# Fast path of the two-layer attention kernel: order of the weight factor slots, guarded ring fetches, deferred outer adds in the K/Q phase, and a rescheduled start-up

A Trainium2 kernel in Tile, reviewed for correctness before it was run.

## The reference

~~~python
import numpy as np
import jax
import jax.numpy as jnp
def _softmax(x, axis=-1):
    return jax.nn.softmax(x, axis=axis)
def _gelu(x):
    return jax.nn.gelu(x, approximate=True)
def _silu(x):
    return jax.nn.silu(x)
def _sigmoid(x):
    return jax.nn.sigmoid(x)
def _layernorm(x, axis=-1, eps=1e-5):
    m = jnp.mean(x, axis=axis, keepdims=True)
    v = jnp.var(x, axis=axis, keepdims=True)
    return (x - m) / jnp.sqrt(v + eps)
def _scatter_add(tgt, idx, src, axis=0):
    return tgt.at[idx].add(src)
def _segment_sum(src, seg, n):
    return jax.ops.segment_sum(src, seg, n)
kernel_name = 'mk_conv_seq_d2_conv_nchw512_64207e'
def setup_inputs(seed: int = 0):
    np.random.seed(seed)
    _w = jnp.asarray
    def _rec_inputs():
        import jax
        import jax.numpy as jnp
        _gk = jax.random.key(seed)
        x = -0.0002928 + 1 * jax.random.normal(jax.random.fold_in(_gk, 1), (8, 512, 32, 32), jnp.float32)
        return x
    x = _rec_inputs()
    def _L0_conv_setup():
        import jax, jax.numpy as jnp
        import numpy as np
        GROUPS = 8
        N_HEADS = 8
        EPS = 1e-05
        key = jax.random.key(seed)
        ks = jax.random.split(key, 3)
        B, C, H, W = (8, 512, 32, 32)
        x = jax.random.normal(ks[0], (B, C, H, W), dtype=jnp.float32)
        qkv_w = jax.random.normal(ks[1], (3 * C, C), dtype=jnp.float32) * (1.0 / np.sqrt(C))
        proj_w = jax.random.normal(ks[2], (C, C), dtype=jnp.float32) * (1.0 / np.sqrt(C))
        return {'x': x, 'norm_gamma': jnp.ones((C,), jnp.float32), 'norm_beta': jnp.zeros((C,), jnp.float32), 'qkv_w': qkv_w, 'qkv_b': jnp.zeros((3 * C,), jnp.float32), 'proj_w': proj_w, 'proj_b': jnp.zeros((C,), jnp.float32)}
    _L0_conv_all = _L0_conv_setup()
    _L0_conv_in = {k: v for k, v in _L0_conv_all.items() if k in ('norm_gamma', 'norm_beta', 'qkv_w', 'qkv_b', 'proj_w', 'proj_b', )}
    del _L0_conv_all
    def _L1_conv_setup():
        import jax, jax.numpy as jnp
        import numpy as np
        EPS = 1e-05
        GROUPS = 8
        NUM_HEADS = 8
        def _group_norm(x, w, b):
            B, C, H, W = x.shape
            xg = x.reshape(B, GROUPS, -1)
            mean = xg.mean(axis=-1, keepdims=True)
            var = xg.var(axis=-1, keepdims=True)
            xn = ((xg - mean) * jax.lax.rsqrt(var + EPS)).reshape(B, C, H, W)
            return xn * w[None, :, None, None] + b[None, :, None, None]
        key = jax.random.key(seed)
        ks = jax.random.split(key, 6)
        C = 512
        s = 1.0 / np.sqrt(C)
        return {'x': jax.random.normal(ks[0], (8, C, 32, 32), dtype=jnp.float32), 'gn_w': jnp.ones((C,), jnp.float32), 'gn_b': jnp.zeros((C,), jnp.float32), 'wq': jax.random.normal(ks[1], (C, C), jnp.float32) * s, 'bq': jnp.zeros((C,), jnp.float32), 'wk': jax.random.normal(ks[2], (C, C), jnp.float32) * s, 'bk': jnp.zeros((C,), jnp.float32), 'wv': jax.random.normal(ks[3], (C, C), jnp.float32) * s, 'bv': jnp.zeros((C,), jnp.float32), 'wp': jax.random.normal(ks[4], (C, C), jnp.float32) * s, 'bp': jnp.zeros((C,), jnp.float32)}
    _L1_conv_all = _L1_conv_setup()
    _L1_conv_in = {k: v for k, v in _L1_conv_all.items() if k in ('gn_w', 'gn_b', 'wq', 'bq', 'wk', 'bk', 'wv', 'bv', 'wp', 'bp', )}
    del _L1_conv_all
    return {
        "x": x,
        "L0_conv_norm_gamma": _L0_conv_in["norm_gamma"],
        "L0_conv_norm_beta": _L0_conv_in["norm_beta"],
        "L0_conv_qkv_w": _L0_conv_in["qkv_w"],
        "L0_conv_qkv_b": _L0_conv_in["qkv_b"],
        "L0_conv_proj_w": _L0_conv_in["proj_w"],
        "L0_conv_proj_b": _L0_conv_in["proj_b"],
        "L1_conv_gn_w": _L1_conv_in["gn_w"],
        "L1_conv_gn_b": _L1_conv_in["gn_b"],
        "L1_conv_wq": _L1_conv_in["wq"],
        "L1_conv_bq": _L1_conv_in["bq"],
        "L1_conv_wk": _L1_conv_in["wk"],
        "L1_conv_bk": _L1_conv_in["bk"],
        "L1_conv_wv": _L1_conv_in["wv"],
        "L1_conv_bv": _L1_conv_in["bv"],
        "L1_conv_wp": _L1_conv_in["wp"],
        "L1_conv_bp": _L1_conv_in["bp"],
    }
def reference(x, L0_conv_norm_gamma, L0_conv_norm_beta, L0_conv_qkv_w, L0_conv_qkv_b, L0_conv_proj_w, L0_conv_proj_b, L1_conv_gn_w, L1_conv_gn_b, L1_conv_wq, L1_conv_bq, L1_conv_wk, L1_conv_bk, L1_conv_wv, L1_conv_bv, L1_conv_wp, L1_conv_bp):
    import jax
    import jax.numpy as jnp
    def _L0_conv_ref(x, norm_gamma, norm_beta, qkv_w, qkv_b, proj_w, proj_b):
        import jax, jax.numpy as jnp
        import numpy as np
        GROUPS = 8
        N_HEADS = 8
        EPS = 1e-05
        B, C, H, W = x.shape
        nh = N_HEADS
        hd = C // nh
        scale = hd ** (-0.5)
        S = H * W
        xg = x.reshape(B, GROUPS, -1)
        mean = xg.mean(axis=-1, keepdims=True)
        var = xg.var(axis=-1, keepdims=True)
        xn = ((xg - mean) * jax.lax.rsqrt(var + EPS)).reshape(B, C, H, W)
        xn = xn * norm_gamma[None, :, None, None] + norm_beta[None, :, None, None]
        qkv = jnp.einsum('oc,bchw->bohw', qkv_w, xn) + qkv_b[None, :, None, None]
        qkv = qkv.reshape(B, 3, nh, hd, S)
        q, k, v = (qkv[:, 0], qkv[:, 1], qkv[:, 2])
        attn = jax.nn.softmax(jnp.einsum('bhds,bhdt->bhst', q, k) * scale, axis=-1)
        out = jnp.einsum('bhst,bhdt->bhds', attn, v).reshape(B, C, H, W)
        return x + jnp.einsum('oc,bchw->bohw', proj_w, out) + proj_b[None, :, None, None]
    def _L1_conv_ref(x, gn_w, gn_b, wq, bq, wk, bk, wv, bv, wp, bp):
        import jax, jax.numpy as jnp
        import numpy as np
        EPS = 1e-05
        GROUPS = 8
        NUM_HEADS = 8
        def _group_norm(x, w, b):
            B, C, H, W = x.shape
            xg = x.reshape(B, GROUPS, -1)
            mean = xg.mean(axis=-1, keepdims=True)
            var = xg.var(axis=-1, keepdims=True)
            xn = ((xg - mean) * jax.lax.rsqrt(var + EPS)).reshape(B, C, H, W)
            return xn * w[None, :, None, None] + b[None, :, None, None]
        B, C, H, W = x.shape
        n_heads = NUM_HEADS
        d = C // n_heads
        scale = 1.0 / np.sqrt(d)
        x_flat = x.reshape(B, C, H * W).transpose(0, 2, 1)
        xn = _group_norm(x, gn_w, gn_b).reshape(B, C, H * W).transpose(0, 2, 1)
        q = (xn @ wq.T + bq).reshape(B, H * W, n_heads, d)
        k = (xn @ wk.T + bk).reshape(B, H * W, n_heads, d)
        v = (xn @ wv.T + bv).reshape(B, H * W, n_heads, d)
        attn = jnp.einsum('bnhd,bmhd->bhnm', q, k) * scale
        attn = jax.nn.softmax(attn, axis=-1)
        out = jnp.einsum('bhnm,bmhd->bnhd', attn, v).reshape(B, H * W, C)
        out = out @ wp.T + bp
        out = out + x_flat
        return out.transpose(0, 2, 1).reshape(B, C, H, W)
    def _gn(v, G=32, eps=1e-5):
        B_, C_, H_, W_ = v.shape
        g = v.reshape(B_, G, C_ // G, H_, W_)
        m = jnp.mean(g, axis=(2, 3, 4), keepdims=True)
        s = jnp.var(g, axis=(2, 3, 4), keepdims=True)
        return ((g - m) / jnp.sqrt(s + eps)).reshape(v.shape)
    def _ln_c(v, eps=1e-6):
        m = jnp.mean(v, axis=1, keepdims=True)
        s = jnp.var(v, axis=1, keepdims=True)
        return (v - m) / jnp.sqrt(s + eps)
    def _ln_t(v, eps=1e-5):
        m = jnp.mean(v, axis=-1, keepdims=True)
        s = jnp.var(v, axis=-1, keepdims=True)
        return (v - m) / jnp.sqrt(s + eps)
    def _to_tokens(v):
        B_, C_, H_, W_ = v.shape
        return v.reshape(B_, C_, H_ * W_).transpose(0, 2, 1)
    def _from_tokens(t, like):
        B_, C_, H_, W_ = like.shape
        return t.transpose(0, 2, 1).reshape(B_, C_, H_, W_)
    x = _L0_conv_ref(x, L0_conv_norm_gamma, L0_conv_norm_beta, L0_conv_qkv_w, L0_conv_qkv_b, L0_conv_proj_w, L0_conv_proj_b)
    x = _L1_conv_ref(x, L1_conv_gn_w, L1_conv_gn_b, L1_conv_wq, L1_conv_bq, L1_conv_wk, L1_conv_bk, L1_conv_wv, L1_conv_bv, L1_conv_wp, L1_conv_bp)
    return x
~~~

## The kernel before

This version passed the check below.

Parts that the change does not touch are left out, as marked.

~~~python
from collections import deque
from contextlib import ExitStack
import concourse.bass as bass
import concourse.tile as tile
from concourse import mybir
from concourse._compat import with_exitstack
from concourse.masks import make_identity
F32 = mybir.dt.float32
I32 = mybir.dt.int32
AF = mybir.ActivationFunctionType
ALU = mybir.AluOpType
AX = mybir.AxisListType
ET = mybir.EngineType
PSUM = bass.MemoryType.PSUM
DRAM = bass.MemoryType.DRAM
P = 128
B, C, H, W = 8, 512, 32, 32
S = H * W
NH = 8
HD = C // NH
GROUPS = 8
EPS = 1e-5
SCALE = HD ** -0.5
NC = C // P
NT = S // P
HALF = S // 2
HP = NH // 2
NVEC = 6 * NC
GAMMA, BETA, BQ, BK, BP, BV = (i * NC for i in range(6))
SUM_LIMIT = 1e10
LEAD = 2
RP = 32
NQ = P // RP
CH = C // 2
A11, A12, A22, S1, S2, S3, S4 = range(7)
NW = 7
K, V, Q, O = range(4)
FACTOR = {1: A11, 2: A12, 3: S4, 4: A22, 5: S1, 6: S2, 7: S3}
ORDER = (1, 5, 6, 2, 7, 3, 4)
OUTER = (1, 2, 6, 5, 7, 3, 4)
QT = HALF // 2
RING = 8
class Env:
    def vec(self, layer, which, cc):
        at = layer * NVEC + which + cc
        return self.vec_sb[:, at : at + 1]
def make_constants(nc, const, env, vecs):
    env.vec_sb = const.tile([P, 2 * NVEC], F32, name="vec_sb")
    nc.sync.dma_start(env.vec_sb, vecs)
    gsize = C // GROUPS
    env.blk = const.tile([P, P], F32, name="blk")
    nc.gpsimd.memset(env.blk, 0.0)
    for g in range(P // gsize):
        sl = slice(g * gsize, (g + 1) * gsize)
        nc.gpsimd.memset(env.blk[sl, sl], 1.0 / gsize)
    env.neg_half = const.tile([P, NC], F32, name="neg_half")
    nc.gpsimd.memset(env.neg_half, -0.5)
@with_exitstack
def fast_path(
    ctx: ExitStack, tc: tile.TileContext, env: Env, x: bass.AP, wqkv: list, wp: list,
    out: bass.AP,
):
    nc = tc.nc
    xpool = ctx.enter_context(tc.tile_pool(name="xpool", bufs=2))
    acts = ctx.enter_context(tc.tile_pool(name="acts", bufs=1))
    epool = ctx.enter_context(tc.tile_pool(name="epool", bufs=LEAD + 2))
    apool = ctx.enter_context(tc.tile_pool(name="apool", bufs=2))
    small = ctx.enter_context(tc.tile_pool(name="small", bufs=2))
    dram = ctx.enter_context(tc.tile_pool(name="dram", bufs=2, space=DRAM))
    ring = ctx.enter_context(tc.tile_pool(name="ring", bufs=RING))
    wdram = ctx.enter_context(tc.tile_pool(name="wdram", bufs=1, space=DRAM))
    ps, turns = {}, [0]
    out_bias = acts.tile([P, 2, NC], F32, name="out_bias")
    bias_step = acts.tile([P, 2, 2, 2], F32, name="bias_step")
    lmax = acts.tile([RP, RP], F32, name="lmax")
    nc.gpsimd.memset(lmax, 1.0)
    rmax = acts.tile([RP, RP], F32, name="rmax")
    nc.gpsimd.memset(rmax, 1.0)
    jobs = [(b0 + i, layer) for b0 in range(0, B, 2) for layer in range(2) for i in range(2)]
    xs = {}
    todo = []
    clock = [0.0]
    def later(delay, fn):
        todo.append((clock[0] + delay, fn))
    def advance(us):
        clock[0] += us
# ... lines 87 to 90 left out
    def banks(half, use):
# ... lines 92 to 94 left out
        guard = tc.tile_pool(
            name=f"ps{half}_{turns[0]}", bufs=2 if use == "two" else 1, space=PSUM,
            side=("left", "right")[half], reuse_waits="tile",
        )
        ps[half] = (guard, guard.__enter__())
    def two_banks(tag, name):
        return ps[0 if tag == "sc" else 1][1].tile([P, 2, HALF], F32, tag=tag, name=name)
    def bank(half, tag, name):
        return ps[half][1].tile([P, HALF], F32, tag=tag, name=name)
    def raw_block(layer, which, i, j):
        if which == O:
            w, at = wp[layer], 0
        else:
            w, at = wqkv[layer], {Q: 0, K: C, V: 2 * C}[which]
        cols = slice(at + i * CH, at + (i + 1) * CH)
        return w[j * CH : (j + 1) * CH, cols].rearrange("(cc p) o -> p cc o", p=P)
    factors, deep = {}, {}
    def load_blocks(w, layer, which):
        for at, i, j in ((A11, 0, 0), (A12, 0, 1), (A22, 1, 1), (S3, 1, 0)):
            nc.sync.dma_start(w[:, at], raw_block(layer, which, i, j))
    def factor(w, part):
        if part == 0:
            nc.vector.tensor_add(w[:, S1], w[:, S3], w[:, A22])
        elif part == 1:
            nc.vector.tensor_sub(w[:, S2], w[:, S1], w[:, A11])
        elif part == 2:
            nc.vector.tensor_sub(w[:, S3], w[:, A11], w[:, S3])
        else:
            nc.vector.tensor_sub(w[:, S4], w[:, A12], w[:, S2])
    def store_factors(w, layer, which):
        keep = wdram.tile([P, NW, 2, CH], F32, name=f"keep_{which}_{layer}")
        nc.sync.dma_start(keep, w)
        factors[which, layer] = keep
    plan, held, raw = deque(), {}, set()
    def fetch():
        if not plan:
            return
        key = plan.popleft()
        n, which, o = key
        layer = jobs[n][1]
        w = ring.tile([P, NW, P], F32, tag="w", name=f"w_{which}_{n}_{o}")
        held[key] = w
        src = factors[which, layer][:, FACTOR[o]]
        if which in (V, O):
            nc.sync.dma_start(wide(w), src)
        elif (which, layer, o) in deep:
            nc.sync.dma_start(w, deep[which, layer, o])
        else:
            for at, i, j in ((A11, 0, 0), (A12, 0, 1), (A22, 1, 1), (S3, 1, 0)):
                nc.sync.dma_start(w[:, at], src[:, j, i * P : (i + 1) * P])
            raw.add(key)
    def prepare(key):
        if key not in raw:
            return
        raw.discard(key)
        n, which, o = key
        w = held[key]
        for part in range(4):
            factor(w, part)
        keep = wdram.tile([P, NW, P], F32, name=f"deep_{which}_{jobs[n][1]}_{o}")
        deep[which, jobs[n][1], o] = keep
        later(1.0, lambda: nc.sync.dma_start(keep, w))
    def used(key):
        del held[key]
        later(2.5, fetch)
    def wide(w):
        return w.rearrange("p a b -> p (a b)")[:, : 2 * CH].rearrange("p (cc o) -> p cc o", cc=2)
    def load_x(b):
        xs[b] = xpool.tile([P, NC, S], F32, tag="x", name=f"x_{b}")
        for cc in range(NC):
            nc.sync.dma_start(xs[b][:, cc, :], x[b, cc * P : (cc + 1) * P, :])
    def norm_steps(n, alone=False):
        b, layer = jobs[n]
        xt = xs[b]
        stats = small.tile([P, NC, 2, 6], F32, tag="stats", name=f"stats_{n}")
        mv = small.tile([P, NC, 2], F32, tag="mv", name=f"mv_{n}")
        dev = small.tile([P, NC], F32, tag="dev", name=f"dev_{n}")
        mean = small.tile([P, NC], F32, tag="mean", name=f"mean_{n}")
        var = small.tile([P, NC], F32, tag="var", name=f"var_{n}")
        mul = small.tile([P, NC], F32, tag="mul", name=f"mul_{n}")
        g0 = layer * NVEC + GAMMA
        def stat(cc):
            for sh in range(2):
                nc.vector.bn_stats(stats[:, cc, sh, :], xt[:, cc, sh * HALF : (sh + 1) * HALF])
            nc.vector.bn_aggr(mv[:, cc, :], stats[:, cc, :, :].rearrange("p s k -> p (s k)"))
        def group_mean(src, name):
            if alone:
                pm = bank(0, "z", name)
                nc.tensor.matmul(pm[:, :NC], env.blk, src, start=True, stop=True)
                return [(slice(0, P), pm[:, :NC])]
            pm = two_banks("sc", name)
            for h in range(2):
                r = slice(h * HD, (h + 1) * HD)
                nc.tensor.matmul(pm[r, h, :NC], env.blk[r, r], src[r], start=True, stop=True)
            return [(slice(h * HD, (h + 1) * HD), pm[h * HD : (h + 1) * HD, h, :NC]) for h in range(2)]
        def first():
# ... lines 191 to 195 left out
        def second():
            for r, pv in group_mean(dev, f"pvar_{n}"):
                nc.vector.tensor_scalar(var[r], pv, EPS, None, ALU.add)
            nc.gpsimd.tensor_tensor(var, var, env.neg_half, ALU.pow)
        def scale(cc):
            if cc == 0:
                nc.vector.tensor_mul(mul, var, env.vec_sb[:, g0 : g0 + NC])
                xn[0] = acts.tile([P, NC, S], F32, tag="xn", name=f"xn_{n}")
# ... lines 204 to 207 left out
        def shift(cc):
            nc.scalar.activation(
                xn[0][:, cc, :], xn[0][:, cc, :], AF.Identity, bias=env.vec(layer, BETA, cc)
            )
        reads = [lambda cc=cc: stat(cc) for cc in range(NC)]
        steps = [first, second]
        for cc in range(NC + 1):
            def both(cc=cc):
                if cc > 0:
                    shift(cc - 1)
                if cc < NC:
                    scale(cc)
            steps.append(both)
        return reads, steps
    xn, tx, to = [None], [None], [None]
    qt, kt, vt = [None], [None], [None]
    def combine(src, t, part):
        b11, b12 = src[:, 0:2, :HALF], src[:, 0:2, HALF:]
        b21, b22 = src[:, 2:4, :HALF], src[:, 2:4, HALF:]
        if part == 0:
            nc.vector.tensor_sub(t[:, 0], b12, b11)
        elif part == 1:
            nc.vector.tensor_sub(t[:, 1], b22, t[:, 0])
        elif part == 2:
            nc.vector.tensor_sub(b12, b22, b12)
        else:
            nc.vector.tensor_sub(t[:, 2], b21, t[:, 1])
    def right(src, t, o):
        if o in (4, 5, 6):
            return t[:, {5: 0, 6: 1, 4: 2}[o]]
        rows = 0 if o in (1, 7) else 2
        cols = slice(0, HALF) if o in (1, 2) else slice(HALF, S)
        return src[:, rows : rows + 2, cols]
    def inner_sums(part, direct):
        if direct:
            d = deep_x[0]
# ... lines 244 to 248 left out
        else:
# ... lines 250 to 253 left out
            def at(c):
                return d[:, c]
        if part == 0:
            nc.vector.tensor_sub(at(0), blk(0, 1), blk(0, 0))
        elif part == 1:
            nc.vector.tensor_sub(at(1), blk(1, 1), at(0))
        elif part == 2:
            nc.vector.tensor_sub(at(2), blk(1, 1), blk(0, 1))
        else:
            nc.vector.tensor_sub(at(3), blk(1, 0), at(1))
    def chain(product, put5, put, z, y, u, w):
        def step(o):
            product(o, {1: z, 5: w, 6: z, 2: y, 7: z, 3: u, 4: z}[o], o in (1, 5))
            if o == 1:
# ... lines 268 to 280 left out
        return step
    def half_phase(n, which, src, t, group, order):
        steps = []
        for i in range(2):
# ... lines 285 to 287 left out
        for o in order:
            key = (n, which, o)
            thunks.append(lambda o=o: (steps[0](o), advance(1.72)))
            def second(o=o, key=key):
                steps[1](o)
                if key in held:
                    used(key)
                advance(1.72)
            thunks.append(second)
        return thunks
    def v_phase(n, order, first=None):
        vt[0] = acts.tile([P, NT, C], F32, tag="v", name=f"v_{n}")
        dst, src = vt[0], xn[0]
        def group(i):
            s5 = epool.tile([P, 2, HALF], F32, tag="e", name=f"s5_{n}_{i}")[:, 0, :]
            def product(o, ps, start):
                w = first[:, FACTOR[o]] if first is not None else wide(held[n, V, o])
                r = right(src, tx[0], o)
                for ti in range(2):
                    t0 = (2 * i + ti) * P
                    for cc in range(2):
                        nc.tensor.matmul(
                            ps[:, ti * CH : (ti + 1) * CH], r[:, cc, t0 : t0 + P], w[:, cc, :],
                            start=(start and ti == 0 and cc == 0), stop=(cc == 1),
                            skip_group_check=True,
                        )
            def tokens(ps):
                return ps.rearrange("p (t c) -> p t c", t=2)
            def put(oh, sh, ps):
                t0 = sh * NT // 2 + 2 * i
                to_ = dst[:, t0 : t0 + 2, oh * CH : (oh + 1) * CH]
                if sh == 0:
                    nc.scalar.copy(to_, tokens(ps))
                else:
                    nc.vector.tensor_add(to_, tokens(ps), tokens(s5))
            return product, lambda ps: nc.scalar.copy(s5, ps), put
        return half_phase(n, V, src, tx, group, order)
    def proj_phase(n):
        b, layer = jobs[n]
        xt, src = xs[b], qt[0]
        def group(i):
            s5 = epool.tile([P, 2, HALF], F32, tag="e", name=f"s5o_{n}_{i}")
            def at(oh, sh):
                return xt[:, 2 * oh + i, sh * HALF : (sh + 1) * HALF]
            def product(o, ps, start):
                w = wide(held[n, O, o])
                r = right(src, to[0], o)
                for cc in range(2):
                    nc.tensor.matmul(
                        ps, w[:, cc, i * P : (i + 1) * P], r[:, cc, :],
                        start=(start and cc == 0), stop=(cc == 1), skip_group_check=True,
                    )
            def put5(ps):
                for oh in range(2):
                    nc.vector.tensor_add(s5[:, oh, :], ps, at(oh, 1))
            def put(oh, sh, ps):
                oc = 2 * oh + i
                more = s5[:, oh, :] if sh == 1 else at(oh, 0)
                nc.vector.scalar_tensor_tensor(
                    at(oh, sh), ps, out_bias[:, layer, oc : oc + 1], more, ALU.add, ALU.add
                )
                if layer == 1:
                    cols = slice(sh * HALF, (sh + 1) * HALF)
                    nc.sync.dma_start(out[b, oc * P : (oc + 1) * P, cols], at(oh, sh))
            return product, put5, put
        return half_phase(n, O, src, to, group, ORDER)
    def deep_phases(n):
        layer = jobs[n][1]
        dst = {}
        chains = [(K, o) for o in OUTER] + [(Q, o) for o in OUTER]
        tiles = {}
        def begin(c):
            which, o = chains[c]
            if o == OUTER[0]:
                name = "k" if which == K else "q"
                dst[which] = acts.tile([P, NC, S], F32, tag=name, name=f"{name}_{n}")
                (kt if which == K else qt)[0] = dst[which]
            if c + 2 < len(chains):
                prepare((n,) + chains[c + 2])
            e = epool.tile([P, 2, HALF], F32, tag="e", name=f"p_{n}_{c}")
            tiles[which, o] = e
            s5 = small.tile([P, QT], F32, tag="s5", name=f"s5_{n}_{c}", bufs=3)
# ... lines 370 to 382 left out
            }
            lhs = held[n, which, o]
            def bias(oo):
                if o in (1, 6, 7):
# ... lines 387 to 396 left out
            def put(oo, ph, ps):
                to_ = e[:, oo, ph * QT : (ph + 1) * QT]
                b = bias(oo)
                if ph == 0:
                    if b is None:
                        nc.scalar.copy(to_, ps)
                    else:
                        nc.scalar.activation(to_, ps, AF.Identity, bias=b)
                elif b is None:
                    nc.vector.tensor_add(to_, ps, s5)
                else:
                    nc.vector.scalar_tensor_tensor(to_, ps, b, s5, ALU.add, ALU.add)
            return chain(product, lambda ps: nc.scalar.copy(s5, ps), put, z, y, u, w)
        def end(c):
            which, o = chains[c]
            used((n, which, o))
            d = dst[which]
            def quarter(oh, sh):
                return d[:, 2 * oh : 2 * oh + 2, sh * HALF : (sh + 1) * HALF]
            def p(k):
                return tiles[which, k]
            if o == 2:
                nc.vector.tensor_add(quarter(0, 0), p(1), p(2))
            elif o == 6:
                nc.vector.tensor_add(p(6), p(6), p(1))
            elif o == 5:
                nc.vector.tensor_add(quarter(0, 1), p(6), p(5))
            elif o == 7:
                nc.vector.tensor_add(p(7), p(7), p(6))
                nc.vector.tensor_add(quarter(1, 1), p(7), p(5))
            elif o == 3:
                nc.vector.tensor_add(quarter(0, 1), quarter(0, 1), p(3))
            elif o == 4:
                nc.vector.tensor_add(quarter(1, 0), p(7), p(4))
        live = {}
        def thunk(c, j):
            def go():
                if j == 0:
                    live[c] = begin(c)
                live[c](ORDER[j])
                if j == 6:
                    end(c)
                advance(0.43)
            return go
        at = sorted((7 * c + 2 * j, c, j) for c in range(len(chains)) for j in range(7))
        return [thunk(c, j) for _, c, j in at]
    def plain_weights(n):
        layer = jobs[n][1]
        w = acts.tile([P, NC, C], F32, tag="deep", name="w_last")
        nc.sync.dma_start(w, wp[layer].rearrange("(cc p) o -> p cc o", p=P))
        return w
    def plain_proj(n, w):
        b, layer = jobs[n]
        xt = xs[b]
        for sh in range(2):
            cols = slice(sh * HALF, (sh + 1) * HALF)
            for oc in range(NC):
# ... lines 454 to 459 left out
                nc.vector.scalar_tensor_tensor(
                    xt[:, oc, cols], ps, out_bias[:, layer, oc : oc + 1], xt[:, oc, cols],
                    ALU.add, ALU.add,
                )
                nc.sync.dma_start(out[b, oc * P : (oc + 1) * P, cols], xt[:, oc, cols])
                advance(3.5)
    class Attention:
        def __init__(self, n):
            self.n, self.q, self.k, self.v = n, qt[0], kt[0], vt[0]
            if n + 1 == len(jobs):
                self.groups = [(hp, sh) for sh in range(2) for hp in range(HP)]
            else:
                self.groups = [(hp, sh) for hp in range(HP) for sh in range(2)]
            self.steps = [(g, kc) for g in range(len(self.groups)) for kc in range(NT)]
            self.es, self.acc, self.po = {}, {}, {}
        def scores(self, i):
# ... lines 476 to 480 left out
            for h in range(2):
                for j in range(2):
                    r = slice(j * HD, (j + 1) * HD)
                    k0 = kc * P + h * HD
                    nc.tensor.matmul(
                        sc[h * HD : (h + 1) * HD, j, :], k[r, hp, k0 : k0 + HD],
                        q[r, hp, sh * HALF : (sh + 1) * HALF], start=True, stop=True,
                    )
            e = epool.tile([P, 2, HALF], F32, tag="e", name=f"e_{n}_{i}")
            nc.scalar.activation(e, sc, AF.Exp, scale=SCALE)
            es[i] = e
            if kc == 1:
                acc[g] = apool.tile([P, 2, HALF], F32, tag="acc", name=f"acc_{n}_{g}")
# ... lines 494 to 512 left out
        def finish(self, g):
# ... lines 514 to 518 left out
            r = small.tile([P, RP], F32, tag="r", name=f"r_{n}_{g}")
            nc.vector.tensor_reduce(
                r, a.rearrange("p j (b e) -> p (j b) e", e=RP), AX.X, ALU.add,
                apply_transpose=True,
            )
            lr = small.tile([RP, NQ, RP], F32, tag="lr", name=f"lr_{n}_{g}")
            for i in range(NQ):
                nc.sync.dma_start(lr[:, i, :], r[i * RP : (i + 1) * RP, :])
            p = po.pop(g)
            px = apool.tile([P, HALF], F32, tag="px", name=f"px_{n}_{g}")
            nc.scalar.copy(px, p[:, 0, :])
            nc.vector.tensor_add(q[:, hp, cols], p[:, 1, :], px)
            rd = dram.tile([2, HALF], F32, tag="rd", name=f"rd_{n}_{g}")
            rb = apool.tile([P, HALF], F32, tag="rb", name=f"rb_{n}_{g}")
            def invert():
                lt = small.tile([RP, RP], F32, tag="lt", name=f"lt_{n}_{g}")
                ri = small.tile([RP, RP], F32, tag="ri", name=f"ri_{n}_{g}")
                rt = small.tile([RP, RP], F32, tag="rt", name=f"rt_{n}_{g}")
                nc.vector.tensor_reduce(lt, lr.rearrange("p a b -> p b a"), AX.X, ALU.add)
                nc.vector.reciprocal(ri, lt)
                nc.vector.transpose(rt, ri)
                nc.sync.dma_start(rd.rearrange("j (b e) -> (j b) e", e=RP), rt)
                nc.vector.tensor_max(lmax, lmax, lt)
                nc.vector.tensor_max(rmax, rmax, ri)
                for j in range(2):
                    nc.sync.dma_start(
                        rb[j * HD : (j + 1) * HD, :], rd[j : j + 1, :].to_broadcast([HD, HALF])
                    )
            def normalise():
                nc.vector.tensor_mul(q[:, hp, cols], q[:, hp, cols], rb)
            ends = g + 1 == len(groups)
            later(6.0 if ends else 7.6, invert)
            later(11.5 if ends else 14.6, normalise)
        def run(self, chores):
            steps = self.steps
            for i in range(2, len(steps) + LEAD):
                if i < len(steps):
                    self.scores(i)
                self.values(i - LEAD)
                g, kc = steps[i - LEAD]
                if kc == NT - 1:
                    self.finish(g)
# ... lines 561 to 564 left out
    def judge():
        nc.vector.tensor_max(lmax, lmax, rmax)
        worst = small.tile([RP, RP], F32, tag="worst", name="worst")
        nc.vector.tensor_copy(worst, lmax)
        nc.vector.tensor_reduce(worst[:, 0:1], lmax, AX.X, ALU.max)
        turned = small.tile([RP, RP], F32, tag="turned", name="turned")
        nc.vector.transpose(turned, worst)
        top = small.tile([1, 1], F32, tag="top", name="top")
        nc.vector.tensor_reduce(top, turned[0:1, :], AX.X, ALU.max)
        nc.vector.tensor_scalar(env.sound, top, SUM_LIMIT, None, ALU.is_le)
    def sums(n):
        def start():
            tx[0] = acts.tile([P, 3, 2, HALF], F32, tag="t", name=f"t_{n}")
            combine(xn[0], tx[0], 0)
        return [start] + [lambda part=part: combine(xn[0], tx[0], part) for part in (1, 2, 3)]
    def out_sums(n, src):
        def start():
            to[0] = acts.tile([P, 3, 2, HALF], F32, tag="k", name=f"to_{n}")
            combine(src, to[0], 0)
        later(12.6, start)
        for part in range(1, 4):
            later(12.6 + part * 1.7, lambda part=part: combine(src, to[0], part))
    def deep_sums(n, direct_at, other_at):
        def start():
            d = acts.tile([P, 4, 7, QT], F32, tag="deep", name=f"deep_{n}")
            deep_x[0], deep_t[0] = d[:, :, :4, :], d[:, :, 4:, :]
        later(direct_at - 0.1, start)
        for part in range(4):
            later(direct_at + 1.7 * part, lambda part=part: inner_sums(part, True))
            later(other_at + 1.7 * part, lambda part=part: inner_sums(part, False))
    def extend_plan(n):
        plan.extend((n, V, o) for o in ORDER)
        plan.extend((n - 1, O, o) for o in ORDER)
        plan.extend((n, which, o) for which in (K, Q) for o in OUTER)
    def first_blocks(w, layer, which, delay):
        for part in range(4):
            later(delay + 1.7 * part, lambda part=part: factor(w, part))
        later(delay + 6.0, lambda: store_factors(w, layer, which))
    def make_out_bias(w, layer):
        pb = two_banks("sc", f"pb_{layer}")
        for oc in range(NC):
            i, o0 = oc // 2, (oc % 2) * P
            for cc in range(NC):
                at = {(0, 0): A11, (0, 1): A12, (1, 0): S3, (1, 1): A22}[i, cc // 2]
                nc.tensor.matmul(
                    pb[:, 0, oc : oc + 1], w[:, at, cc % 2, o0 : o0 + P],
                    env.vec(layer, BV, cc), start=(cc == 0), stop=(cc == NC - 1),
                )
        a0 = layer * NVEC + BP
        nc.vector.tensor_add(out_bias[:, layer, :], pb[:, 0, :NC], env.vec_sb[:, a0 : a0 + NC])
    def first_factors(chores, which_layers):
        box = []
        def start():
            box.append(acts.tile([P, 2, NW, 2, CH], F32, tag="deep", name=f"raw_{len(factors)}"))
            for i, (which, layer) in enumerate(which_layers):
                load_blocks(box[0][:, i], layer, which)
        chores[3] = start
        at = 14
        for i, (which, layer) in enumerate(which_layers):
            if which == O:
                chores[at] = lambda i=i, layer=layer: make_out_bias(box[0][:, i], layer)
            for part in range(4):
                at += 4
                chores[at] = lambda i=i, part=part: factor(box[0][:, i], part)
            chores[at + 1] = lambda i=i, which=which, layer=layer: store_factors(
                box[0][:, i], layer, which
            )
# ... lines 632 to 641 left out
    v0 = acts.tile([P, NW, 2, CH], F32, tag="q", name="raw_v0")
    load_blocks(v0, 0, V)
    k0 = acts.tile([P, NW, 2, CH], F32, tag="k", name="raw_k0")
    load_blocks(k0, 0, K)
    load_x(1)
    for layer in range(2):
        for i, which in enumerate((BK, BQ)):
            a0 = layer * NVEC + which
            nc.gpsimd.tensor_sub(
                bias_step[:, layer, i, :], env.vec_sb[:, a0 : a0 + 2],
                env.vec_sb[:, a0 + 2 : a0 + 4],
            )
    reads, steps = norm_steps(0, alone=True)
    for step in reads + steps:
        step()
    t = sums(0)
    first = v_phase(0, (1, 2, 6, 5, 7, 3, 4), v0)
    for thunk in first[:4]:
        thunk()
    for step in (
        t[0], t[1], lambda: factor(v0, 0), lambda: factor(v0, 1), t[2], lambda: factor(v0, 2),
        lambda: factor(v0, 3), t[3],
    ):
        step()
    store_factors(v0, 0, V)
    first_blocks(k0, 0, K, 0.1)
    deep_sums(0, 7.0, 14.0)
    def second_blocks():
        q0 = acts.tile([P, NW, 2, CH], F32, tag="k", name="raw_q0")
        load_blocks(q0, 0, Q)
        first_blocks(q0, 0, Q, 6.0)
    def first_plan():
        plan.extend((0, K, o) for o in OUTER)
        for _ in range(len(OUTER)):
            fetch()
    def second_plan():
        plan.extend((0, Q, o) for o in OUTER)
        fetch()
    later(7.5, first_plan)
    later(9.0, second_blocks)
    for thunk in first[4:-1]:
        thunk()
    advance(0.0)
    rest = first[-1:]
    for n in range(-1, len(jobs)):
        last = n + 1 == len(jobs)
        if n >= 0:
            chores = {}
            if last:
                w = plain_weights(n)
            else:
                t = sums(n + 1)
                chores = dict(zip((4, 8, 12, 16), reads))
                chores.update(zip((24, 32, 36, 40, 44, 48, 52), steps))
                chores.update({56: t[0], 60: t[1]})
# ... lines 697 to 703 left out
                for i, fn in more.items():
                    while i in chores:
                        i += 1
                    chores[i] = fn
                chores[61] = lambda: (extend_plan(n + 1), [fetch() for _ in range(RING)])
            att.run(chores)
            banks(0, "one")
# ... lines 711 to 719 left out
            out_sums(n, qt[0])
            deep_sums(n + 1, 4.0, 27.0)
            for thunk in v_phase(n + 1, ORDER):
                thunk()
            proj = proj_phase(n)
            for thunk in proj[:-1]:
                thunk()
            rest = proj[-1:]
        both = deep_phases(n + 1)
        prepare((n + 1, K, OUTER[0]))
        prepare((n + 1, K, OUTER[1]))
        both[0]()
        rest[0]()
        if n >= 0 and jobs[n][1] == 1 and jobs[n][0] + 2 < B:
            load_x(jobs[n][0] + 2)
        reads = steps = []
        if n + 2 < len(jobs):
            reads, steps = norm_steps(n + 2)
            if jobs[n + 2][1] == 1:
                for i, step in enumerate(reads):
                    later(9.0 + 6.0 * i, step)
                reads = []
        for i, thunk in enumerate(both[1:-3]):
            if n < 0 and i == 14:
                second_plan()
            thunk()
        att_n = n + 1
        banks(0, "two")
        att = Attention(att_n)
        att.scores(0)
        both[-3]()
        att.scores(1)
        both[-2]()
        both[-1]()
        banks(1, "two")
    for half in (1, 0):
        ps.pop(half)[0].__exit__(None, None, None)
@with_exitstack
def general_path(
    ctx: ExitStack, tc: tile.TileContext, env: Env, x: bass.AP, wqkv: list, wp: list,
    bv: bass.AP, out: bass.AP,
):
    nc = tc.nc
    QB = 256
    QPB = QB // P
    const = ctx.enter_context(tc.tile_pool(name="gconst", bufs=1))
    xpool = ctx.enter_context(tc.tile_pool(name="gx", bufs=1))
    acts = ctx.enter_context(tc.tile_pool(name="gacts", bufs=1))
    ppool = ctx.enter_context(tc.tile_pool(name="gp", bufs=4))
    ptpool = ctx.enter_context(tc.tile_pool(name="gpt", bufs=2))
    small = ctx.enter_context(tc.tile_pool(name="gsmall", bufs=2))
    ps_sc = ctx.enter_context(tc.tile_pool(name="gps_sc", bufs=2, space=PSUM))
    ps_tp = ctx.enter_context(tc.tile_pool(name="gps_tp", bufs=2, space=PSUM))
    ps_acc = ctx.enter_context(tc.tile_pool(name="gps_acc", bufs=2, space=PSUM))
    ident = const.tile([P, P], F32, name="ident")
    make_identity(nc, ident)
    wqkv_sb = [const.tile([P, NC, 3 * C], F32, name=f"wqkv_sb{i}") for i in range(2)]
    wp_sb = [const.tile([P, NC, C], F32, name=f"wp_sb{i}") for i in range(2)]
    bv_sb = [const.tile([P, C], F32, name=f"bv_gb{i}") for i in range(2)]
    for i in range(2):
        nc.sync.dma_start(wqkv_sb[i], wqkv[i].rearrange("(cc p) o -> p cc o", p=P))
        nc.sync.dma_start(wp_sb[i], wp[i].rearrange("(cc p) o -> p cc o", p=P))
        nc.sync.dma_start(bv_sb[i], bv[i : i + 1, :].to_broadcast([P, C]))
    def group_norm(layer, xt):
        stats = small.tile([P, NC, 2, 6], F32, tag="stats", name=f"gstats{layer}")
        mv = small.tile([P, NC, 2], F32, tag="mv", name=f"gmv{layer}")
# ... lines 786 to 789 left out
        pm = ps_acc.tile([P, 512], F32, tag="acc", name=f"gpm{layer}")
        nc.tensor.matmul(pm[:, :NC], env.blk, mv[:, :, 0], start=True, stop=True)
        mean = small.tile([P, NC], F32, tag="mean", name=f"gmean{layer}")
        nc.vector.tensor_copy(mean, pm[:, :NC])
        dev = small.tile([P, NC], F32, tag="dev", name=f"gdev{layer}")
# ... lines 795 to 797 left out
        pv = ps_acc.tile([P, 512], F32, tag="acc", name=f"gpvar{layer}")
        nc.tensor.matmul(pv[:, :NC], env.blk, dev, start=True, stop=True)
        var = small.tile([P, NC], F32, tag="var", name=f"gvar{layer}")
        nc.vector.tensor_scalar(var, pv[:, :NC], EPS, None, ALU.add)
        nc.gpsimd.tensor_tensor(var, var, env.neg_half, ALU.pow)
        mul = small.tile([P, NC], F32, tag="mul", name=f"gmul{layer}")
        g0 = layer * NVEC + GAMMA
        nc.vector.tensor_mul(mul, var, env.vec_sb[:, g0 : g0 + NC])
        xn = acts.tile([P, NC, S], F32, tag="xn", name=f"gxn{layer}")
# ... lines 807 to 815 left out
    def projections(layer, xn):
        w = wqkv_sb[layer]
        q = acts.tile([P, NC, S], F32, tag="q", name=f"gq{layer}")
        k = acts.tile([P, NC, S], F32, tag="k", name=f"gk{layer}")
        v = acts.tile([P, NT, C], F32, tag="v", name=f"gv{layer}")
        for oc in range(NC):
            for which, dst, bias in ((0, q, BQ), (1, k, BK)):
                for sh in range(2):
                    cols = slice(sh * HALF, (sh + 1) * HALF)
                    o0 = which * C + oc * P
                    ps = ps_acc.tile([P, 512], F32, tag="acc", name=f"gpqk{layer}_{oc}_{which}_{sh}")
# ... lines 827 to 831 left out
                    if which == 0:
                        nc.vector.tensor_scalar(
                            dst[:, oc, cols], ps, env.vec(layer, bias, oc), SCALE, ALU.add, ALU.mult
                        )
                    else:
# ... lines 837 to 839 left out
        for t in range(NT):
            ps = ps_acc.tile([P, 512], F32, tag="acc", name=f"gpv{layer}_{t}")
# ... lines 842 to 848 left out
    def attention(layer, q, k, v):
        for hp in range(HP):
            for qb in range(S // QB):
                tag = f"{layer}_{hp}_{qb}"
                pT = [
                    ptpool.tile([P, NT, QB], F32, tag="pT", name=f"gpT{tag}_{j}") for j in range(2)
                ]
                for ql in range(QPB):
                    q0 = qb * QB + ql * P
                    for j in range(2):
                        rows = slice(j * HD, (j + 1) * HD)
                        sc = ps_sc.tile([P, S], F32, tag="sc", name=f"gsc{tag}_{ql}_{j}")
                        for sh in range(2):
                            cols = slice(sh * HALF, (sh + 1) * HALF)
                            nc.tensor.matmul(
                                sc[:, cols], q[rows, hp, q0 : q0 + P], k[rows, hp, cols],
                                start=True, stop=True,
                            )
                        nmax = small.tile([P, 1], F32, tag="nmax", name=f"gnmax{tag}_{ql}_{j}")
                        rsum = small.tile([P, 1], F32, tag="rsum", name=f"grsum{tag}_{ql}_{j}")
                        nc.vector.tensor_reduce(nmax, sc, AX.X, ALU.max, negate=True)
                        e = ppool.tile([P, S], F32, tag="e", name=f"ge{tag}_{ql}_{j}")
# ... lines 871 to 873 left out
                        for half in range(2):
                            tp = ps_tp.tile([P, 4, P], F32, tag="tp", name=f"gtp{tag}_{ql}_{j}_{half}")
# ... lines 876 to 881 left out
                po = ps_acc.tile([P, 512], F32, tag="acc", name=f"gpo{tag}")
# ... lines 883 to 890 left out
    def project_out(layer, o, xt):
        for oc in range(NC):
            for sh in range(2):
                cols = slice(sh * HALF, (sh + 1) * HALF)
                ps = ps_acc.tile([P, 512], F32, tag="acc", name=f"gpp{layer}_{oc}_{sh}")
# ... lines 896 to 903 left out
    with tc.For_i(0, B, 1) as b:
        xt = xpool.tile([P, NC, S], F32, tag="x", name="gxt")
# ... lines 906 to 922 left out
):
    nc = tc.nc
    env = Env()
    const = ctx.enter_context(tc.tile_pool(name="const", bufs=1))
    env.sound = const.tile([1, 1], I32, name="sound")
# ... lines 928 to 933 left out
def kernel(**inputs):
# ... lines 935 to 963 left out
    d = {
        name: nc.dram_tensor(name, v.shape, mybir.dt.from_np(v.dtype), kind="ExternalInput").ap()
        for name, v in arrays.items()
    }
    out = nc.dram_tensor("out_dram", (B, C, S), F32, kind="ExternalOutput").ap()
# ... lines 969 to 976 left out
~~~

## The change

The seven Winograd factor slots are renumbered so that the four raw quarter blocks sit in slots 0 to 3 in memory order, which lets one contiguous DMA replace four in a raw K/Q fetch. The outer adds of the K/Q phase go into a queue and are issued between later products, so that VectorE does not stall at the end of each chain; one more `epool` buffer pays for the longer tile lives. The start-up factors K at once and stores V later. Second-layer normalisation statistics move into the attention chores, and `fetch` never holds more than `RING` tiles.

~~~diff
--- before.py
+++ after.py
@@ -31,9 +31,9 @@
 LEAD = 2
 RP = 32
 NQ = P // RP
 CH = C // 2
-A11, A12, A22, S1, S2, S3, S4 = range(7)
+A11, S3, A12, A22, S1, S2, S4 = range(7)
 NW = 7
 K, V, Q, O = range(4)
 FACTOR = {1: A11, 2: A12, 3: S4, 4: A22, 5: S1, 6: S2, 7: S3}
 ORDER = (1, 5, 6, 2, 7, 3, 4)
@@ -62,9 +62,9 @@
 ):
     nc = tc.nc
     xpool = ctx.enter_context(tc.tile_pool(name="xpool", bufs=2))
     acts = ctx.enter_context(tc.tile_pool(name="acts", bufs=1))
-    epool = ctx.enter_context(tc.tile_pool(name="epool", bufs=LEAD + 2))
+    epool = ctx.enter_context(tc.tile_pool(name="epool", bufs=LEAD + 3))
     apool = ctx.enter_context(tc.tile_pool(name="apool", bufs=2))
     small = ctx.enter_context(tc.tile_pool(name="small", bufs=2))
     dram = ctx.enter_context(tc.tile_pool(name="dram", bufs=2, space=DRAM))
     ring = ctx.enter_context(tc.tile_pool(name="ring", bufs=RING))
@@ -109,10 +109,11 @@
         cols = slice(at + i * CH, at + (i + 1) * CH)
         return w[j * CH : (j + 1) * CH, cols].rearrange("(cc p) o -> p cc o", p=P)
     factors, deep = {}, {}
     def load_blocks(w, layer, which):
-        for at, i, j in ((A11, 0, 0), (A12, 0, 1), (A22, 1, 1), (S3, 1, 0)):
-            nc.sync.dma_start(w[:, at], raw_block(layer, which, i, j))
+        for i in range(2):
+            for j in range(2):
+                nc.sync.dma_start(w[:, 2 * j + i], raw_block(layer, which, i, j))
     def factor(w, part):
         if part == 0:
             nc.vector.tensor_add(w[:, S1], w[:, S3], w[:, A22])
         elif part == 1:
@@ -126,9 +127,9 @@
         nc.sync.dma_start(keep, w)
         factors[which, layer] = keep
     plan, held, raw = deque(), {}, set()
     def fetch():
-        if not plan:
+        if not plan or len(held) == RING:
             return
         key = plan.popleft()
         n, which, o = key
         layer = jobs[n][1]
@@ -139,10 +140,9 @@
             nc.sync.dma_start(wide(w), src)
         elif (which, layer, o) in deep:
             nc.sync.dma_start(w, deep[which, layer, o])
         else:
-            for at, i, j in ((A11, 0, 0), (A12, 0, 1), (A22, 1, 1), (S3, 1, 0)):
-                nc.sync.dma_start(w[:, at], src[:, j, i * P : (i + 1) * P])
+            nc.sync.dma_start(wide(w), src)
             raw.add(key)
     def prepare(key):
         if key not in raw:
             return
@@ -414,29 +414,37 @@
             def quarter(oh, sh):
                 return d[:, 2 * oh : 2 * oh + 2, sh * HALF : (sh + 1) * HALF]
             def p(k):
                 return tiles[which, k]
+            def add(to_, a, b):
+                outer.append(lambda: nc.vector.tensor_add(to_, a, b))
             if o == 2:
-                nc.vector.tensor_add(quarter(0, 0), p(1), p(2))
+                add(quarter(0, 0), p(1), p(2))
             elif o == 6:
-                nc.vector.tensor_add(p(6), p(6), p(1))
+                add(p(6), p(6), p(1))
             elif o == 5:
-                nc.vector.tensor_add(quarter(0, 1), p(6), p(5))
+                add(quarter(0, 1), p(6), p(5))
             elif o == 7:
-                nc.vector.tensor_add(p(7), p(7), p(6))
-                nc.vector.tensor_add(quarter(1, 1), p(7), p(5))
+                add(p(7), p(7), p(6))
+                add(quarter(1, 1), p(7), p(5))
             elif o == 3:
-                nc.vector.tensor_add(quarter(0, 1), quarter(0, 1), p(3))
+                add(quarter(0, 1), quarter(0, 1), p(3))
             elif o == 4:
-                nc.vector.tensor_add(quarter(1, 0), p(7), p(4))
+                add(quarter(1, 0), p(7), p(4))
         live = {}
+        outer = deque()
         def thunk(c, j):
             def go():
                 if j == 0:
                     live[c] = begin(c)
                 live[c](ORDER[j])
+                if ORDER[j] in (7, 3) and outer:
+                    outer.popleft()()
                 if j == 6:
                     end(c)
+                    if c + 1 == len(chains):
+                        while outer:
+                            outer.popleft()()
                 advance(0.43)
             return go
         at = sorted((7 * c + 2 * j, c, j) for c in range(len(chains)) for j in range(7))
         return [thunk(c, j) for _, c, j in at]
@@ -598,15 +606,15 @@
         plan.extend((n, which, o) for which in (K, Q) for o in OUTER)
     def first_blocks(w, layer, which, delay):
         for part in range(4):
             later(delay + 1.7 * part, lambda part=part: factor(w, part))
-        later(delay + 6.0, lambda: store_factors(w, layer, which))
+        later(delay + 5.3, lambda: store_factors(w, layer, which))
     def make_out_bias(w, layer):
         pb = two_banks("sc", f"pb_{layer}")
         for oc in range(NC):
             i, o0 = oc // 2, (oc % 2) * P
             for cc in range(NC):
-                at = {(0, 0): A11, (0, 1): A12, (1, 0): S3, (1, 1): A22}[i, cc // 2]
+                at = 2 * (cc // 2) + i
                 nc.tensor.matmul(
                     pb[:, 0, oc : oc + 1], w[:, at, cc % 2, o0 : o0 + P],
                     env.vec(layer, BV, cc), start=(cc == 0), stop=(cc == NC - 1),
                 )
@@ -662,24 +670,27 @@
         t[0], t[1], lambda: factor(v0, 0), lambda: factor(v0, 1), t[2], lambda: factor(v0, 2),
         lambda: factor(v0, 3), t[3],
     ):
         step()
-    store_factors(v0, 0, V)
-    first_blocks(k0, 0, K, 0.1)
-    deep_sums(0, 7.0, 14.0)
+    for part in range(4):
+        factor(k0, part)
+    store_factors(k0, 0, K)
+    deep_sums(0, 0.5, 7.5)
     def second_blocks():
         q0 = acts.tile([P, NW, 2, CH], F32, tag="k", name="raw_q0")
         load_blocks(q0, 0, Q)
-        first_blocks(q0, 0, Q, 6.0)
+        first_blocks(q0, 0, Q, 8.0)
     def first_plan():
         plan.extend((0, K, o) for o in OUTER)
         for _ in range(len(OUTER)):
             fetch()
     def second_plan():
         plan.extend((0, Q, o) for o in OUTER)
-        fetch()
-    later(7.5, first_plan)
+        while len(held) < RING and plan:
+            fetch()
+    later(12.0, first_plan)
     later(9.0, second_blocks)
+    later(35.0, lambda: store_factors(v0, 0, V))
     for thunk in first[4:-1]:
         thunk()
     advance(0.0)
     rest = first[-1:]
@@ -734,14 +745,10 @@
             load_x(jobs[n][0] + 2)
         reads = steps = []
         if n + 2 < len(jobs):
             reads, steps = norm_steps(n + 2)
-            if jobs[n + 2][1] == 1:
-                for i, step in enumerate(reads):
-                    later(9.0 + 6.0 * i, step)
-                reads = []
         for i, thunk in enumerate(both[1:-3]):
-            if n < 0 and i == 14:
+            if n < 0 and i == 28:
                 second_plan()
             thunk()
         att_n = n + 1
         banks(0, "two")
~~~

## The check

The check is the build for the chip, then a run in the instruction-level simulator with its race detector on. The run must end, and the outputs must be finite and agree with the reference within bounds. The ways it can end:

A. it passes
B. a data race: two accesses to the same memory (SBUF, PSUM or DRAM) that nothing orders, a PSUM bank conflict among them
C. a semaphore race: a wait that different increments can meet, or an increment or clear that is not ordered with a wait and can change what the wait sees
D. deadlock or hang: instructions wait on each other for ever, whether the build finds the cycle, the simulator stops, or the run times out
E. NaN or inf turns up in an output or on the way
F. wrong values: finite, but they differ from the reference by more than the check allows
G. a read of memory that was never written or still holds another tile's data, or an access out of bounds
H. the build refuses the kernel: no space, an operand or instruction that the hardware rules do not allow, or a check of the builder such as low-precision accumulation
I. the chip stops the program with an error

## The review, before the run

**Factor slots.** The new order is A11=0, S3=1, A12=2, A22=3, S1=4, S2=5, S4=6. `load_blocks` writes slot `2 * j + i`: (0,0)→0, (1,0)→1, (0,1)→2, (1,1)→3, which agree with the names.
- `make_out_bias` uses `2 * (cc // 2) + i`, the same map, and still runs before S3 is overwritten.
- In `fetch`, `wide(w)` puts element (cc, o) at flat cc·256+o, which is slot 2·cc + o//128. This equals the old four copies under the new numbers.
- `factor` fills 4, 5 and 6 and rewrites 1, so the `keep` stores read no unwritten slot. `FACTOR` is symbolic.

**Deferred outer adds.** Chain c runs at ticks 7c+2j. Pops come at 7c+8 and 7c+10, and `end(c)` pushes at 7c+12. At most two adds are pushed per chain and two popped in the next, in FIFO order, and the operands are bound when pushed. The last chain drains the queue. `scores(0)` and `scores(1)` read only `quarter(0, 0)` of q and the first key columns. Q's first add is issued at tick 71, and K is complete at tick 57. Q's `quarter(0, 1)` gets its last add at tick 99, after `scores(0)`, but no score step reads it until `att.run`.

**epool slots (5).** Last uses for K in chain order are p1 29, p2 22, p6 43, p5 45, p7 57, p3 50, p4 57. When chain 6 starts at 42, chains 2 to 5 are live, so it takes the fifth slot. Chain 13 at 91 finds chains 9 to 12 live, again five. `scores(0)` after tick 97 finds chains 11, 12 and 13, so it is the fourth; `scores(1)` is also the fourth. Four slots would have been short; five suffice in program order, so no slot cycle exists.

**Single-buffer tags at start-up.** The clock is 6.88 when the queue is filled.
- `second_blocks` runs at 17.2. The last q0 factor is due at 30.3 and its store at 30.5; both fire after deep thunk 14, factor first. The earlier version also ran such a pair in one batch.
- `k_0` is first written at thunk 19, after that store, so slot "k" is free.
- `raw_v0` is stored at about 42 (thunk 41). `q_0` is first written at thunk 68, so slot "q" is free. V factors are not fetched before attention 0.

**Ring.** `first_plan` runs at 18.92, before the first `prepare`, and holds 7. At i == 28 three chains are done and 4 are held. `second_plan` fetches 4 Q tiles, and the next three `used` calls bring the rest at about ticks 38, 45 and 52. `prepare` needs them at 35 (the first, already held) through 63, 70 and 77 (the last three). `factors[Q, 0]` exists by then. In the steady state, held plus pending fetches never exceeds 8, so the new guard drops no needed fetch.

**Statistics.** `reads` for layer 1 now land on chores 4, 8, 12 and 16, before `first` at 24. x was finished by `rest[0]()`. The visible `first_factors` keys (3, 14, 18, 22, …) do not collide with them.

**Races and numerics.** No PSUM use changes. SBUF and DRAM tiles go through Tile, which orders the moved accesses. The sums are the same operations in the same order.

**Least trusted: SBUF space.** Per partition:

| Pool | Bytes |
|---|---|
| const | 768 |
| xpool | 32768 |
| acts | 106816 |
| epool | 20480 |
| apool | 16384 |
| small | about 6400 |
| ring | 28672 |
| total | about 212288 |

The Trainium skill's SBUF page leaves about 208 KiB (212992) after the descriptor scratch. The margin is a few hundred bytes, and it holds only if the lines left out allocate no further sizeable tile. Nothing around those gaps suggests one: the visible users name all their tiles.

Chances: A 86%, B 1%, C 1%, D 3%, E 1%, F 2%, G 1%, H 5%, I 0%.

Forecast: A

## The result

The version passed the check. It also gave the right result on a Trainium2 chip.

## An earlier try

An earlier version of this change read memory that it had not written, or went out of bounds:

~~~text
RuntimeError: Attempt to read data for sbuf tensor w_2_0_1_464 (id: 57) accessed memory that's uninitialized
~~~

From that version to this one:

~~~diff
--- before.py
+++ after.py
@@ -741,19 +741,19 @@
         prepare((n + 1, K, OUTER[1]))
         both[0]()
         rest[0]()
         if n >= 0 and jobs[n][1] == 1 and jobs[n][0] + 2 < B:
             load_x(jobs[n][0] + 2)
         reads = steps = []
         if n + 2 < len(jobs):
             reads, steps = norm_steps(n + 2)
         for i, thunk in enumerate(both[1:-3]):
-            if n < 0 and i == 32:
+            if n < 0 and i == 28:
                 second_plan()
             thunk()
         att_n = n + 1
         banks(0, "two")
         att = Attention(att_n)
         att.scores(0)
         both[-3]()
         att.scores(1)
         both[-2]()
~~~

## Which parts matter

Each of these was run through the same check:

- the change without its part at lines 35 to 66 (from `A11, A12, A22, S1, S2, S3, S4 = range(7)`) of the kernel before: read memory that it had not written, or went out of bounds ("RuntimeError: Attempt to read data for sbuf tensor raw_v0_124 (id: 15) accessed memory that's uninitialized")
- the change without its part at lines 113 to 130 (from `for at, i, j in ((A11, 0, 0), (A12, 0, 1), (A22, 1, 1), (S3, 1, 0)):`) of the kernel before: passed the check

## Why

**Fetch before prepare, at start-up.** This is a place with little slack, and the earlier try shows it.

- `fetch` writes a raw K or Q tile with `nc.sync.dma_start(wide(w), src)`. That fills slots 0 to 3 only and marks the key with `raw.add(key)`.
- `prepare` fills slots 4, 5 and 6 and rewrites S3. If the key is not yet in `raw`, it returns without a word, and no later call repeats it.
- For chain c+2, `prepare` runs inside `begin(c)`. The first Q chain is chain 7, so its `prepare` runs in `begin(5)`.

The sort key is 7c+2j. The first four thunks have keys 0, 2, 4 and 6. From key 6 to key 97 there is one thunk per key, so a key t in that range has list index t−3. `begin(5)` has key 35 and index 32. Because the loop walks `both[1:-3]`, that is i = 31.

With `i == 32`, `second_plan` came after `begin(5)`. `prepare` found nothing, the tile was fetched afterwards, and slots 4 to 6 stayed unwritten. The message names `w_2_0_1_464`, which is Q, job 0, o = 1. The printed difference between that try and this version is this one number.

With `i == 28` the fetch precedes `begin(5)` by three thunks. Four Q tiles are fetched at once. The other three come as K tiles are released, near keys 38, 45 and 52, before their `prepare` calls at 63, 70 and 77. By this count any i up to 31 would do for `prepare` (not run). At the lower end, `factors[Q, 0]` must exist; its store falls due at 30.5 and fires with the thunk at i = 13.

**Slot numbers.** `w[:, 2 * j + i]` and the wide fetch agree with `A11, S3, A12, A22, S1, S2, S4 = range(7)`. The run without lines 35 to 66 keeps the old numbering, in which S3 is slot 5, while the loads write slots 0 to 3. `factor(v0, 0)` then reads slot 5, and the run stopped on `raw_v0_124`. So the new access forms need the new numbering.

**Loads and guard.** Lines 113 to 130 hold both the rewritten `load_blocks` and the test `len(held) == RING`. Without them the check passed. The old list of block names resolves to the same four slots, and the guard is not needed for a correct result here.

**Deferred adds.** `add` binds its operands when called. Pops come in chain c+1 at keys 7c+15 and 7c+17, after the push at 7c+12, and the last `end` empties the queue. `scores(0)` and `scores(1)` read finished K and `quarter(0, 0)` of Q, whose add is issued at key 71. Without the final drain, the add into `quarter(1, 0)` of Q would be lost (not run).

**Start-up stores.** In `first_blocks` the last factor is at delay + 5.1 and the store at delay + 5.3. A store placed before that factor would read S4 unwritten (not run).

**Not settled.** The `epool` buffer count shares a part with the slot names; that run got through the build with `LEAD + 2` and stopped on the names, so no run changes the buffer count alone. The space margin is not shown either, only that the build accepted it. Nothing here measures speed.

## On a chip

This version also gave the right result on a Trainium2 chip, so the simulator pass does not stand alone. The Trainium skill's DMA page says that DMAs from one issuing engine need not complete in order, so the moved loads and stores rest on the semaphores that Tile generates. One correct chip run agrees with that but does not explore other timings.

## The review in hindsight

The forecast was right. The deciding step is the ring paragraph: "At i == 28 three chains are done and 4 are held", then "prepare needs them at 35 (the first, already held)". That is the order whose reversal broke the earlier try. The slot check, "which agree with the names", is the other one that a run confirms.

Two flaws are real. The review treated the `second_plan` position as one item among many and did not give the bound: key 35 is i = 31, so the slack is three thunks, and `prepare` stays silent if it is missed. It gave its least trust to SBUF space instead, which the build accepted.

It also stated "Four slots would have been short". It counted each tile as live from `begin`, where `epool.tile` is called, although a slot is taken at the first write. The writes of `e` are in `put`, which comes after at least one product. Chain 6 begins at key 42, and p6 and p5 are released at keys 43 and 45, possibly before that write. The claim that five suffice is unharmed; the claim that four fail was not proved.

## What to carry to other kernels

When a helper returns quietly if its work is not yet queued, turn both call sites into one common index and write down the last position at which the queueing call still comes first. Here one loop index decided between a pass and a read of unwritten memory. When slot numbers are renamed, look for every access that computes a slot by arithmetic instead of by name; names and arithmetic have to agree. Count a tile's slot from its first write, not from the call that declares it.
